# A change to a kernel

A Trainium2 kernel in raw Bass. Each change is traced through the code before it is run; then its result is given, and at the end why.

## The inputs

From the reference program:

~~~python
kernel_name = 'mk_macaron_d1_jaxref_r8_a5b7fc'
~~~

The reference program's inputs, by name, type and shape:

~~~text
L0_attn_x: float32 [1, 1024, 256]
L0_attn_Wq: float32 [256, 256]
L0_attn_Wk: float32 [256, 256]
L0_attn_Wv: float32 [256, 256]
L0_attn_Wo: float32 [256, 256]
L0_attn_norm_w: float32 [256]
L0_ffn_gate_w: float32 [16, 256]
L0_ffn_sgate_w: float32 [1, 256]
L0_ffn_w13: float32 [16, 352, 256]
L0_ffn_w2: float32 [16, 256, 176]
L0_ffn_shared_gate_up_w: float32 [1408, 256]
L0_ffn_shared_down_w: float32 [256, 704]
~~~

## The kernel

This version passes the check below. Parts that the changes do not touch are left out, as marked.

~~~python
from contextlib import ExitStack
import numpy as np
import concourse.bass as bass
from concourse import mybir
F32 = mybir.dt.float32
F32R = mybir.dt.float32r
I32 = mybir.dt.int32
ALU = mybir.AluOpType
ACT = mybir.ActivationFunctionType
AX = mybir.AxisListType
P = 128
N = 1024
D = 256
KD = D // P
HALF = 512
NE, TOPK = 16, 4
FE, FS = 176, 704
GRP = 16
NJ = -(-(NE * FE + FS) // P)
LAST = P // 2
assert NE * FE + FS == (NJ - 1) * P + LAST
NG = NJ * P // GRP
WC = 2 * KD * P + D
NC = NE + 1
NT = N // P
CH = 64
NH = 2
LN_EPS, RMS_EPS = 1e-5, 1e-6
UNITS = 2 * NJ
TURN = 8
NM = UNITS // TURN
LAG = 7
# ... lines 33 to 40 stand in the diff
    shape[axis] = n
    return a.broadcast_to(shape)
def macaron(nc, xT, wffn, wgate, wkqv, woT, normw, consts, out):
    ctx = ExitStack()
    def sb(name, shape, dt=F32):
        return ctx.enter_context(nc.sbuf_tensor(name, shape, dt))
    def sem(name):
        return ctx.enter_context(nc.semaphore(name))
    with ctx:
        ps = ctx.enter_context(nc.psum_tensor("ps", [P, 8, HALF], F32))
        coef_dram = nc.dram_tensor("coef_groups", [NG, N], F32, kind="Internal").ap()
        cst = sb("cst", [P, C_ALL])
        X = sb("X", [P, KD, N])
        XN = sb("XN", [P, KD, N])
        XH = sb("XH", [P, KD, N], F32R)
        XL = sb("XL", [P, KD, N], F32R)
        WR = sb("WR", [P, NJ, WC])
        WH = [sb(f"WH{p}", [P, WC], F32R) for p in range(2)]
        WL = [sb(f"WL{p}", [P, WC], F32R) for p in range(2)]
        WG = sb("WG", [P, KD, NC])
        WA = sb("WA", [P, KD, 3 * D])
        WO = sb("WO", [P, NH, D])
        nw = sb("nw", [P, NH])
        eps_ln = sb("eps_ln", [P, 1])
        eps_rms = sb("eps_rms", [P, 1])
        one = sb("one", [P, 1])
        zeros = sb("zeros", [P, HALF], mybir.dt.bfloat16)
        mean_of = sb("mean_of", [P, P])
        ar = sb("ar", [P, 15 * HALF])
        def area(at, n):
            return ar[:, at:at + n]
        Dv = sb("Dv", [P, NQ, KD, QUART])
        Sq = [area(q * HALF, HALF).rearrange("p (k n) -> p k n", k=KD) for q in range(NQ)]
        Lv = [area(4 * HALF + q * QUART, QUART) for q in range(NQ)]
        Rs = [area(6 * HALF + q * QUART, QUART) for q in range(NQ)]
        STAT_BANK = (4, 6, 5, 7)
        CB = [area(2 * p * HALF, N) for p in range(2)]
        Sg = [area((4 + h) * HALF, HALF) for h in range(2)]
        Hu = [area((6 + i) * HALF, HALF) for i in range(TURN)]
        Hf = [Dv[:, h, :, :].rearrange("p k n -> p (k n)") for h in range(2)]
        HH = [sb(f"HH{h}", [P, HALF], F32R) for h in range(2)]
        HL = [sb(f"HL{h}", [P, HALF], F32R) for h in range(2)]
        lg = sb("lg", [P, NT, NE])
        pe_ = sb("pe_", [P, NT, NE])
        pr = sb("pr", [P, NT, NE])
        m8 = sb("m8", [P, NT, 8])
        t1 = sb("t1", [P, NT])
        t2 = sb("t2", [P, NT])
        sgt = sb("sgt", [P, NT])
        gt = sb("gt", [P, NT, NE])
# ... lines 91 to 120 stand in the diff
        s_cb = [sem(f"s_cb{p}") for p in range(2)]
        s_set = sem("s_set")
        s_mean, s_d, s_sq, s_var, s_ln, s_rs, s_xn, s_xh, s_xl, s_xr = (
            sem(n) for n in "s_mean s_d s_sq s_var s_ln s_rs s_xn s_xh s_xl s_xr".split())
        s_lg, s_lgc, s_ex, s_sgx, s_coef, s_ct, s_cts, s_chain = (
# ... lines 126 to 134 stand in the diff
            if isinstance(v, int) and v <= 0:
                return
            eng.wait_ge(s, v)
        def half(h):
            return slice(h * HALF, (h + 1) * HALF)
        def quarter(q):
            return slice(q * QUART, (q + 1) * QUART)
        def static(x, value=None):
            return isinstance(x, int) and value in (None, x)
        W2 = slice(2 * KD * P, WC)
        def w1(j):
            return slice(0, KD * P) if static(j, NJ - 1) else slice(0, 2 * KD * P)
        def is_last(u):
            return static(u) and u >= UNITS - 2
        def rows(u):
            return slice(P - LAST, P) if is_last(u) else slice(0, P)
        def split_buffers(u, h):
            if static(u) and u >= UNITS - 4:
# ... lines 153 to 159 stand in the diff
                body(m)
            body(last)
        def ffn_turn(f, m, k, split_h, split_w1, split_w2):
            if k % 2 == 0 and not (static(m, NM - 1) and k == TURN - 2) and not (static(m, 0) and k == 0):
                split_w1(f, TURN // 2 * m + k // 2 + 1, (k // 2 + 1) % 2)
            if not static(m, 0) or k >= SPLIT:
                split_h(TURN * m + k - SPLIT, k % 2)
            if k % 2 == 1 and (not static(m, 0) or k >= SPLIT - 1):
# ... lines 168 to 176 left out
        def _(sp):
            def load_w(j, p):
                sp.dma_start(WR[:, bass.ds(j, 1), :], wffn[bass.ds(j, 1), :, :].rearrange("a p n -> p a n")).then_inc(s_wr[p], 16)
            def load_cb(j, p):
                src = coef_dram[bass.ds(j * (P // GRP), P // GRP), :]
                sp.dma_start(CB[p], spread(src, 1, GRP)).then_inc(s_cb[p], 16)
            for q in range(NQ):
                sp.dma_start(X[:, :, quarter(q)], xT[:, :, quarter(q)]).then_inc(s_xin[q], 16)
            sp.dma_start(WG[:, :, :], wgate).then_inc(s_wg, 16)
            for j in range(RUN):
# ... lines 187 to 189 left out
                if j == 1:
                    sp.dma_start(cst[:, :], consts).then_inc(s_cst, 16)
# ... lines 192 to 194 left out
            for f in range(2):
                sp.wait_ge(s_cts, f + 1)
                er = NE * (FE // GRP)
                rows = coef_dram[0:er, :].rearrange("(e r) n -> e r n", r=FE // GRP)
                sp.dma_start(rows, spread(cT[0:NE, :], 1, FE // GRP)).then_inc(s_cg, 16)
                sp.dma_start(coef_dram[er:NG, :].rearrange("(a r) n -> a r n", a=1),
                             spread(cT[NE:NC, :], 1, NG - er)).then_inc(s_cg, 16)
# ... lines 202 to 220 left out
            for q in range(NQ):
                sp.wait_ge(s_xr, 2 * NQ + q + 1)
                sp.dma_start(out[:, :, quarter(q)], X[:, :, quarter(q)]).then_inc(s_out, 16)
            sp.wait_ge(s_out, 16 * NQ)
        @block.tensor
        def _(pe):
            def keep_warm(n, bank):
                for _ in range(n):
                    pe.matmul(ps[:, bank, :], zeros[:, 0:P], zeros[:, :], start=True, stop=True)
            def stat(q, of_squares):
                for k in range(KD):
                    x = Sq[q][:, k, :] if of_squares else X[:, k, quarter(q)]
                    mm = pe.matmul(ps[:, STAT_BANK[q], 0:QUART], mean_of[:, :], x, start=k == 0, stop=k == KD - 1)
                mm.then_inc(s_var if of_squares else s_mean, 1)
            def mean(c, q):
                if c == 0:
                    pe.wait_ge(s_xin[q], 16)
                else:
                    pe.wait_ge(s_xr, NQ * (c - 1) + q + 1)
                stat(q, False)
            def var(c, q):
                pe.wait_ge(s_sq, NQ * c + q + 1)
# ... lines 243 to 254 left out
            def logit(f, t):
                if t == 0 and f == 0:
                    pe.wait_ge(s_wg, 16)
                pe.wait_ge(s_xn, 2 * NQ * f + t * P // QUART + 1)
                for k in range(KD):
                    mm = pe.matmul(ps[:, 0, t * NC:(t + 1) * NC], XN[:, k, t * P:(t + 1) * P], WG[:, k, :],
                                   start=k == 0, stop=k == KD - 1)
                if t == NT - 1:
                    mm.then_inc(s_lg, 1)
            def turn_coefs(f):
# ... lines 265 to 267 left out
                for t in range(NT):
                    mm = pe.transpose(ps[0:NC, 1 + t // 4, (t % 4) * P:(t % 4 + 1) * P], cf[:, t, :], ident)
                mm.then_inc(s_ct, 1)
            def clear(f):
                pe.wait_ge(s_cts, f + 1)
                for bank in range(4):
                    pe.matmul(ps[:, bank, :], zeros[:, 0:P], zeros[:, :], start=True, stop=False, skip_group_check=True)
            def first(f, u, j, p, h):
                if static(u) and u < 2:
                    pe.wait_ge(s_xl, 2 * f * NQ + 2 * h + 2)
# ... lines 278 to 280 left out
                for what, bank, done, freed in layers[:1] if is_last(u) else layers:
                    wait(pe, freed, UNITS * f + u - 1)
                    n = 0
                    for w, x in ((WH, XH), (WH, XL), (WL, XH)):
                        for k in range(KD):
                            col = (what * KD + k) * P
                            mm = pe.matmul(ps[:, bank + h, :], w[p][:, col:col + P], x[:, k, half(h)],
                                           start=n == 0, stop=n == 5)
                            if n == 5:
                                mm.then_inc(done, 1)
                            n += 1
                            if static(u, 0) and 6 * what + n <= NT:
                                logit(f, 6 * what + n - 1)
            def second(f, u, j, p, h, stop):
# ... lines 295 to 298 left out
                if is_last(u):
                    passes = ((WH, hh, slice(0, P)), (WL, hh, rows(u)))
                else:
                    passes = ((WH, hh, slice(0, P)), (WH, hl, slice(0, P)), (WL, hh, slice(0, P)))
                for n, (w, x, r) in enumerate(passes):
                    for k in range(KD):
                        col = 2 * KD * P + k * P
                        mm = pe.matmul(ps[:, 2 * h + k, :], w[p][r, col:col + P], x[r, :], start=False,
                                       stop=stop and n == len(passes) - 1, skip_group_check=True)
                mm.then_inc(s_l2, 1)
            def ffn(f):
                def late(m, k):
                    second(f, TURN * m + k, TURN // 2 * m + k // 2, k // 2 % 2, k % 2,
                           static(m, NM - 1) and k >= TURN - 2)
                def turn(m):
                    for k in range(TURN):
                        first(f, TURN * m + k, TURN // 2 * m + k // 2, k // 2 % 2, k % 2)
                        if static(m, 0) and k == 2:
                            turn_coefs(f)
                        if static(m, 0) and k == LAG:
                            clear(f)
                        if not static(m, 0) or k >= LAG:
                            late(m, k - LAG)
                turns(pe, turn, NM - 1)
                for k in range(TURN - LAG, TURN):
# ... lines 324 to 370 stand in the diff
                    wait(pe, a_sm, t + 1)
                    wait(pe, a_s1, t + 1)
                    wait(pe, a_ow, t)
                    for h in range(NH):
                        pe.matmul(ps[:, 1, h * P:(h + 1) * P], Va[p][:, h * P:(h + 1) * P], SM[p][:, h * P:(h + 1) * P],
# ... lines 376 to 396 stand in the diff
                def product(q):
# ... lines 398 to 404 stand in the diff
                    for d in range(KD):
                        for k in range(NH):
                            mm = pe.matmul(ps[:, Y_BANK[q], d * QUART:(d + 1) * QUART], WO[:, k, d * P:(d + 1) * P],
                                           OT[:, k, quarter(q)], start=k == 0, stop=k == NH - 1)
# ... lines 409 to 434 stand in the diff
                mean(2, 1)
                rms(3)
            for f in range(2):
                norm_stats(2 * f, 2 * f)
                ffn(f)
                if f == 0:
                    norm_stats(1)
                    attention()
        @block.scalar
        def _(act):
            def norm_scale(c):
                def square(q):
                    act.wait_ge(s_d, NQ * c + q + 1)
                    act.activation(Sq[q], Dv[:, q, :, :], ACT.Square).then_inc(s_sq, 1)
                def scale(q):
                    act.wait_ge(s_var, NQ * c + q + 1)
                    act.activation(Lv[q], ps[:, STAT_BANK[q], 0:QUART], ACT.Ln, bias=eps_ln[:, :]).then_inc(s_ln, 1)
                    act.wait_ge(s_ln, NQ * c + q + 1)
                    act.activation(Rs[q], Lv[q], ACT.Exp, scale=-0.5).then_inc(s_rs, 1)
                def high(q):
                    act.wait_ge(s_xn, NQ * c + q + 1)
                    act.activation(XH[:, :, quarter(q)], XN[:, :, quarter(q)], ACT.Copy).then_inc(s_xh, 1)
                for q in range(2):
                    square(q)
                for q in range(2):
                    scale(q)
# ... lines 461 to 463 left out
                if c == 0:
                    split_w1(0, 0, 0)
                for q in range(2, NQ):
                    scale(q)
                for q in range(2, NQ):
                    high(q)
            def split_w(f, j, p, cols, freed, count, done):
                if f == 0:
                    act.wait_ge(s_wr[p], 16 * (j // 2 + 1) if static(j) else 8 * (j - p) + 16)
                wait(act, freed, count)
                w = WR[:, bass.ds(j, 1), cols].rearrange("p a n -> p (a n)")
                act.activation(WH[p][:, cols], w, ACT.Copy).then_inc(done, 1)
            def split_w1(f, j, p):
                split_w(f, j, p, w1(j), s_u, (UNITS - 2) * f + 2 * j - 2, s_w1h)
            def split_w2(f, j, p):
                split_w(f, j, p, W2, s_l2, UNITS * f + 2 * j - 2, s_w2h)
            def router(f):
                split_w1(f, 1, 1)
                act.wait_ge(s_lgc, f + 1)
                act.activation(pe_[:, :, :], lg[:, :, :], ACT.Exp).then_inc(s_ex, 1)
                sgate = ps[:, 0, 0:NT * NC].rearrange("p (t c) -> p t c", c=NC)[:, :, NE]
                act.activation(sgt[:, :], sgate, ACT.Exp, scale=-1.0).then_inc(s_sgx, 1)
            def ffn(f):
                def silu(u, h):
                    wait(act, s_g, UNITS * f + u + 1)
                    wait(act, s_hu, UNITS * f + u - 1)
                    gate = slice(0, LAST) if is_last(u) else rows(u)
                    act.activation(Sg[h][rows(u), :], ps[gate, 4 + h, :], ACT.Silu).then_inc(s_si, 1)
                def high(u, h):
                    wait(act, s_tc, UNITS * f + u + 1)
                    if static(u) and u >= UNITS - 4:
                        wait(act, s_g, UNITS * (f + 1))
                    else:
                        wait(act, s_l2, UNITS * f + u - 1)
                    act.activation(split_buffers(u, h)[0][rows(u), :], Hf[h][rows(u), :], ACT.Copy).then_inc(s_hh, 1)
                def turn(m):
                    for k in range(TURN):
                        if static(m, NM - 1):
                            ffn_turn(f, m, k, high, split_w1, split_w2)
# ... lines 503 to 509 stand in the diff
                ffn_tail(f, high, split_w2)
            def attention():
                for k in range(KD):
                    if k == 0:
                        act.wait_ge(s_l2, UNITS)
                        act.wait_ge(s_wa, 48)
# ... lines 516 to 565 stand in the diff
                def square(q):
                    act.wait_ge(a_ow, NT // NQ * (q + 1))
                    act.activation(Os[q], OT[:, :, quarter(q)], ACT.Square).then_inc(f_sq, 1)
                def rms(q):
                    act.wait_ge(f_ss, q + 1)
# ... lines 571 to 586 stand in the diff
            act.wait_ge(s_set, 1)
            norm_scale(0)
            router(0)
            ffn(0)
            act.preload_act_table_set("natural_log_exp_and_others")
            attention()
            norm_scale(2)
            router(1)
            ffn(1)
        @block.gpsimd
        def _(pool):
            def ffn(f):
                def weigh(m, k):
# ... lines 600 to 604 left out
                    pool.tensor_tensor(Hf[h], Hu[k], CB[p][:, half(h)], ALU.mult).then_inc(s_tc, 1)
                def turn(m):
                    for k in range(TURN):
                        weigh(m, k)
                turn(0)
                with pool.Fori(1, NM) as m:
                    turn(m)
            def attention():
# ... lines 613 to 623 stand in the diff
                turn(0)
                with pool.Fori(1, NT // 2) as m:
                    turn(m)
            ffn(0)
            attention()
            ffn(1)
        @block.vector
        def _(dve):
            chain = [0]
            def link(ins):
                chain[0] += 1
                ins.then_inc(s_chain, 1)
                dve.wait_ge(s_chain, chain[0])
            def over_k(a):
                return spread(a, 1, KD)
            def centre(c, q):
                dve.wait_ge(s_mean, NQ * c + q + 1)
                dve.tensor_tensor(Dv[:, q, :, :], X[:, :, quarter(q)], over_k(ps[:, STAT_BANK[q], 0:QUART]),
                                  ALU.subtract).then_inc(s_d, 1)
            def norm(c, begun=0):
                def scale(q):
                    dve.wait_ge(s_rs, NQ * c + q + 1)
                    dve.wait_ge(s_d, NQ * c + q + 1)
                    dve.tensor_tensor(XN[:, :, quarter(q)], Dv[:, q, :, :], over_k(Rs[q]), ALU.mult).then_inc(s_xn, 1)
                def low(q):
                    dve.wait_ge(s_xh, NQ * c + q + 1)
                    dve.tensor_tensor(XL[:, :, quarter(q)], XN[:, :, quarter(q)], XH[:, :, quarter(q)].bitcast(F32),
                                      ALU.subtract).then_inc(s_xl, 1)
                for q in range(begun, 2):
                    centre(c, q)
                scale(0)
                centre(c, 2)
                scale(1)
# ... lines 657 to 665 left out
            def split_w(f, j, p, cols, high, done):
                wait(dve, high, NJ * f + j + 1)
                w = WR[:, bass.ds(j, 1), cols].rearrange("p a n -> p (a n)")
                dve.tensor_tensor(WL[p][:, cols], w, WH[p][:, cols].bitcast(F32), ALU.subtract).then_inc(done, 1)
            def split_w1(f, j, p):
                split_w(f, j, p, w1(j), s_w1h, s_w1l)
# ... lines 672 to 675 left out
            def hidden(f, m, k):
# ... lines 677 to 682 left out
                dve.tensor_tensor(Hu[k][rows(u), :], ps[rows(u), up, :], Sg[h][rows(u), :], ALU.mult).then_inc(s_hu, 1)
            def router(f):
# ... lines 685 to 699 left out
                dve.tensor_reduce(t1[:, :], gt[:, :, :], AX.X, ALU.add)
                link(dve.tensor_copy(cs[0][:, :, NE:2 * NE], eq[:, :, :]))
                a = 0
                for shift in (1, 2, 4, 8):
                    link(dve.tensor_tensor(cs[1 - a][:, :, NE:2 * NE], cs[a][:, :, NE:2 * NE],
                                           cs[a][:, :, NE - shift:2 * NE - shift], ALU.add))
                    a = 1 - a
                hidden(f, 0, 0)
                link(dve.tensor_tensor(lg[:, :, :], cs[a][:, :, NE:2 * NE], experts(t1[:, :]), ALU.add))
                link(dve.scalar_tensor_tensor(pe_[:, :, :], lg[:, :, :], float(TOPK), eq[:, :, :], ALU.is_le, ALU.mult))
                link(dve.tensor_tensor(gt[:, :, :], gt[:, :, :], pe_[:, :, :], ALU.add))
                dve.tensor_tensor(cf[:, :, 0:NE], pr[:, :, :], gt[:, :, :], ALU.mult)
                dve.wait_ge(s_sgx, f + 1)
                link(dve.tensor_scalar(t2[:, :], sgt[:, :], 1.0, None, ALU.add))
                dve.reciprocal(cf[:, :, NE], t2[:, :]).then_inc(s_coef, 1)
            def ffn(f):
                def low(u, h):
                    wait(dve, s_hh, UNITS * f + u + 1)
                    hh, hl = split_buffers(u, h)
                    to = hh[0:LAST, :] if is_last(u) else hl
                    dve.tensor_tensor(to, Hf[h][rows(u), :], hh[rows(u), :].bitcast(F32), ALU.subtract).then_inc(s_hl, 1)
                def turn(m):
                    for k in range(TURN):
                        if static(m, NM - 1):
                            ffn_turn(f, m, k, low, split_w1, split_w2)
                        if not static(m, 0) or k > 0:
                            hidden(f, m, k)
                        if not static(m, NM - 1):
                            ffn_turn(f, m, k, low, split_w1, split_w2)
                turns(dve, turn, NM - 1)
                ffn_tail(f, low, split_w2)
                for q in range(NQ):
                    h = q // 2
                    dve.wait_ge(s_l2, UNITS * (f + 1) - 1 + h)
                    dve.scalar_tensor_tensor(X[:, :, quarter(q)], ps[:, 2 * h:2 * h + 2, q % 2 * QUART:(q % 2 + 1) * QUART], 0.5,
# ... lines 735 to 773 stand in the diff
                        ins.then_inc((a_s1, a_st)[c], 1)
# ... lines 775 to 795 stand in the diff
                    y = ps[:, Y_BANK[q], :].rearrange("p (k n) -> p k n", k=KD)
                    dve.tensor_tensor(Yr[q], y, over_k(Or[q]), ALU.mult).then_inc(f_t, 1)
                    dve.wait_ge(f_t, q + 1)
                    dve.tensor_tensor(X[:, :, quarter(q)], X[:, :, quarter(q)], Yr[q], ALU.add).then_inc(s_xr, 1)
                    if q >= 2:
                        centre(2, q - 2)
            dve.memset(mean_of[:, :], 1.0 / D)
            dve.memset(zeros[:, :], 0.0)
            dve.memset(eps_ln[:, :], LN_EPS)
            dve.memset(eps_rms[:, :], RMS_EPS)
            dve.memset(one[:, :], 1.0).then_inc(s_set, 1)
            for a in range(2):
                dve.memset(cs[a][:, :, 0:NE], 0.0)
                dve.memset(SM[a][:, :], 0.0)
            link(dve.memset(ST[0][:, :, :], 0.0))
# ... lines 811 to 817 left out
def layout(inputs):
    a = {k: np.asarray(v) for k, v in inputs.items()}
    def tiles(w):
        return np.ascontiguousarray(w.reshape(-1, P, w.shape[1]).transpose(1, 0, 2))
    w13, w2 = a["L0_ffn_w13"], a["L0_ffn_w2"]
    sgu, sd = a["L0_ffn_shared_gate_up_w"], a["L0_ffn_shared_down_w"]
    pad = np.zeros((NJ * P - NE * FE - FS, D), w13.dtype)
    gate = np.concatenate([w13[:, :FE].reshape(-1, D), sgu[:FS], pad])
    up = np.concatenate([w13[:, FE:].reshape(-1, D), sgu[FS:], pad])
    down = np.concatenate([w2.transpose(0, 2, 1).reshape(-1, D), sd.T, pad])
    w = np.empty((NJ, P, WC), w13.dtype)
    gate[-P + LAST:] = up[-P:-P + LAST]
    down[-P + LAST:] = down[-P:-P + LAST]
    for i, m in enumerate((gate, up)):
        part = m.reshape(NJ, P, KD, P).transpose(0, 3, 2, 1)
        w[:, :, i * KD * P:(i + 1) * KD * P] = part.reshape(NJ, P, KD * P)
    w[:, :, 2 * KD * P:] = down.reshape(NJ, P, D)
    s, t = np.arange(P)[:, None], np.arange(P)[None, :]
    same = s // CH == t // CH
    tri = (same & (s <= t)).astype(np.float32)
    c = np.zeros((P, C_ALL), np.float32)
# ... lines 839 to 845 stand in the diff
        "wgate": tiles(np.concatenate([a["L0_ffn_gate_w"], a["L0_ffn_sgate_w"]]).T),
        "wkqv": tiles(np.concatenate([a["L0_attn_Wk"], a["L0_attn_Wq"], a["L0_attn_Wv"]]).T),
        "woT": tiles(a["L0_attn_Wo"].T),
        "normw": np.ascontiguousarray(a["L0_attn_norm_w"].reshape(NH, P).T),
        "consts": c,
    }
def kernel(**inputs):
    import concourse.bacc as bacc
# ... lines 854 to 857 left out
    out = nc.dram_tensor("out_t", (P, KD, N), F32, kind="ExternalOutput").ap()
# ... lines 859 to 861 left out
    return np.ascontiguousarray(y.transpose(2, 1, 0).reshape(1, N, D))
~~~

## The check

Each version is built for the chip and then run in the instruction-level simulator with its race detector on. The run must end, and the outputs must be finite and agree with the reference within bounds. A version can fail by a data race, a semaphore race, a deadlock, NaN or inf, wrong values, a read of memory that it has not written, or a refusal by the build. The simulator fills memory that was never written with NaN and refuses most reads of bytes that still belong to an earlier tile.

## Change 1, to the kernel above

~~~diff
--- before.py
+++ after.py
@@ -33,8 +33,8 @@
 SPLIT = LAG - 1
 RUN = 8
 NQ, QUART = 4, N // 4
-C_ID, C_TRI, C_CHUNK = 0, 128, 384
-C_ALL = 386
+C_ID, C_TRI = 0, 128
+C_ALL = 384
 def spread(a, axis, n):
     a = a.unsqueeze(axis)
     shape = list(a.shape)
@@ -91,30 +91,31 @@
         eq = sb("eq", [P, NT, NE])
         cs = [sb(f"cs{i}", [P, NT, 2 * NE]) for i in range(2)]
         cf = sb("cf", [P, NT, NC])
-        cT = sb("cT", [NC, N])
-        GQ = area(0, 8 * HALF).rearrange("p (t n) -> p t n", t=NT)
-        VV = area(8 * HALF, 4 * HALF).rearrange("p (t n) -> p t n", t=NT)
-        E1 = [area(12 * HALF + p * D, D) for p in range(2)]
-        E2 = [area(13 * HALF + p * D, D) for p in range(2)]
-        Su = area(14 * HALF, D).rearrange("p (h n) -> p h n", h=NH)
-        Ga = sb("Ga", [P, D])
-        Ka = [sb(f"Ka{p}", [P, D]) for p in range(2)]
-        QKT = [Dv[:, p, :, :].rearrange("p k (i n) -> p (k i) n", n=P) for p in range(2)]
-        Va = [Dv[:, 2, p, :] for p in range(2)]
-        La = [Dv[:, 3, p, :] for p in range(2)]
+        scratch = sb("scratch", [P, N])
+        cT = scratch[0:NC, :]
+        A = area(0, 2 * N).rearrange("p (h n) -> p h n", h=NH)
+        K = area(2 * N, 2 * N).rearrange("p (h n) -> p h n", h=NH)
+        Q = area(4 * N, 2 * N).rearrange("p (h n) -> p h n", h=NH)
+        E1 = XN
+        V = Dv.rearrange("p q k n -> p (q k) n")
+        ones = scratch[:, 0:QUART]
+        Kg = [area(12 * HALF + p * D, D).rearrange("p (h n) -> p h n", h=NH) for p in range(2)]
+        Qd = [area(13 * HALF + p * D, D).rearrange("p (h n) -> p h n", h=NH) for p in range(2)]
+        Kt = [area(14 * HALF + p * D, D) for p in range(2)]
+        Va = [sb(f"Va{p}", [P, D]) for p in range(2)]
+        Su = sb("Su", [P, NH, P])
         DC = [sb(f"DC{p}", [P, NH, 2]) for p in range(2)]
         SM = [sb(f"SM{p}", [P, NH * P]) for p in range(2)]
         ST = [sb(f"ST{i}", [P, NH, P]) for i in range(4)]
         OT = XN
-        Os = [area(q * HALF, HALF).rearrange("p (k n) -> p k n", k=NH) for q in range(NQ)]
-        Ol = [area(8 * HALF + q * QUART, QUART) for q in range(NQ)]
-        Or = [area(10 * HALF + q * QUART, QUART) for q in range(NQ)]
-        Yr = [area((4 + q) * HALF, HALF).rearrange("p (k n) -> p k n", k=KD) for q in range(2)] + [Dv[:, q, :, :] for q in (2, 3)]
-        SS_BANK, Y_BANK = (6, 0, 7, 1), (4, 5, 3, 2)
+        Os = [a.rearrange("p (k n) -> p k n", k=NH) for a in
+              (scratch[:, HALF:2 * HALF], scratch[:, 0:HALF], area(0, HALF), area(HALF, HALF))]
+        Ol = [area(10 * HALF + q * QUART, QUART) for q in range(NQ)]
+        Or = [area(2 * HALF + q * QUART, QUART) for q in range(NQ)]
+        Yr = [area(at * HALF, HALF).rearrange("p (k n) -> p k n", k=KD) for at in (4, 5, 8, 9)]
+        SS_BANK, Y_BANK = (0, 6, 7, 1), (4, 5, 3, 2)
         ident = cst[:, C_ID:C_ID + P]
-        tri = cst[:, C_TRI:C_TRI + P]
         tri2 = cst[:, C_TRI:C_TRI + NH * P].bitcast(I32)
-        chunk = cst[:, C_CHUNK:C_CHUNK + 2]
         s_xin = [sem(f"s_xin{q}") for q in range(NQ)]
         s_cst, s_wg, s_wa, s_out, s_cg = (sem(n) for n in ("s_cst", "s_wg", "s_wa", "s_out", "s_cg"))
         s_wr = [sem(f"s_wr{p}") for p in range(2)]
@@ -126,9 +127,10 @@
             sem(n) for n in "s_lg s_lgc s_ex s_sgx s_coef s_ct s_cts s_chain".split())
         s_w1h, s_w1l, s_w2h, s_w2l, s_g, s_u, s_si, s_hu, s_tc, s_hh, s_hl, s_l2 = (
             sem(n) for n in "s_w1h s_w1l s_w2h s_w2l s_g s_u s_si s_hu s_tc s_hh s_hl s_l2".split())
-        a_wh, a_wl, a_kq, a_z, a_sg, a_v, a_q, a_g, a_L, a_ex, a_b, a_e, a_dc, a_k, a_qk, a_va, a_c, a_qkT, a_kv, a_sm, \
-            a_su, a_s1, a_st, a_o, a_ow, a_wo = (sem("a_" + n) for n in (
-                "wh wl kq z sg v q g L ex b e dc k qk va c qkT kv sm su s1 st o ow wo").split())
+        a_wh, a_wl, a_kp, a_qp, a_sk, a_sq, a_q, a_wo = (sem("a_" + n) for n in "wh wl kp qp sk sq q wo".split())
+        a_ones, a_g, a_L, a_f, a_A, a_e = (sem("a_" + n) for n in "ones g L f A e".split())
+        a_vp, a_v, a_va, a_qk, a_c, a_kt, a_dc, a_sc, a_kv, a_sm, a_su, a_s1, a_st, a_o, a_ow = (
+            sem("a_" + n) for n in "vp v va qk c kt dc sc kv sm su s1 st o ow".split())
         f_sq, f_ss, f_ln, f_r, f_y, f_t = (sem("f_" + n) for n in "sq ss ln r y t".split())
         block = ctx.enter_context(nc.Block())
         def wait(eng, s, v):
@@ -153,7 +155,7 @@
                 return [a[:, u % 2, half(u // 2 % 2)] for a in (XH, XL)]
             return [a[h][:, :] for a in (HH, HL)]
         def kv_bank(c):
-            return (ps[:, 2, NH * P:2 * NH * P] if c == 0 else ps[:, 7, 0:NH * P]).rearrange("p (h n) -> p h n", h=NH)
+            return ps[:, 6 + c, 0:NH * P].rearrange("p (h n) -> p h n", h=NH)
         def turns(eng, body, last):
             body(0)
             with eng.Fori(1, last) as m:
@@ -324,47 +326,52 @@
                     late(NM - 1, k)
             def attention():
                 pe.wait_ge(a_wl, KD)
+                def project(h, e, cols, bank, done):
+                    n = 0
+                    for w, x in ((WH, XH), (WH, XL), (WL, XH)):
+                        for k in range(KD):
+                            mm = pe.matmul(ps[:, bank + 2 * h + e, :], w[k][:, cols + e * P:cols + (e + 1) * P], x[:, k, half(h)],
+                                           start=n == 0, stop=n == 5)
+                            n += 1
+                    mm.then_inc(done, 1)
+                for cols, bank, done in ((0, 0, a_kp), (D, 4, a_qp)):
+                    for h in range(2):
+                        pe.wait_ge(s_xl, NQ + 2 * h + 2)
+                        for e in range(NH):
+                            project(h, e, cols, bank, done)
                 for t in range(NT):
-                    p, q = t % 2, t * P // QUART
-                    tile = slice(t * P, (t + 1) * P)
-                    pe.wait_ge(s_xl, NQ + q + 1)
-                    for bank, cols, done, freed in ((0, slice(0, 2 * D), a_kq, a_q), (2, slice(2 * D, 3 * D), a_z, a_v)):
-                        wait(pe, freed, t - 1)
-                        n = 0
-                        for x, w in ((XH, WH), (XL, WH), (XH, WL)):
-                            for k in range(KD):
-                                mm = pe.matmul(ps[:, bank + p, 0:cols.stop - cols.start], x[:, k, tile], w[k][:, cols],
-                                               start=n == 0, stop=n == 5)
-                                n += 1
-                        mm.then_inc(done, 1)
-                keep_warm(12, 4)
-                pe.wait_ge(a_q, NT)
+                    if t == 0:
+                        pe.wait_ge(a_sk, 4)
+                    wait(pe, a_v, t - 3)
+                    n = 0
+                    for x, w in ((XH, WH), (XL, WH), (XH, WL)):
+                        for k in range(KD):
+                            mm = pe.matmul(ps[:, t % 4, 0:D], x[:, k, t * P:(t + 1) * P], w[k][:, 2 * D:3 * D],
+                                           start=n == 0, stop=n == 5)
+                            n += 1
+                    mm.then_inc(a_vp, 1)
+                pe.wait_ge(a_q, 4)
+                keep_warm(24, 4)
                 pe.wait_ge(a_v, NT)
-                def sums(t, p):
-                    wait(pe, a_L, t + 1)
-                    wait(pe, a_dc, t)
-                    pe.matmul(ps[:, 6, 0:D], tri, La[p], start=True, stop=True)
+                def turn_k(t, p):
+                    wait(pe, a_qk, t + 1)
+                    wait(pe, a_kt, t)
                     for h in range(NH):
-                        mm = pe.matmul(ps[:, 0, 2 * h:2 * h + 2], La[p][:, h * P:(h + 1) * P], chunk, start=True, stop=True)
-                    mm.then_inc(a_b, 1)
-                def turn_qk(t, p):
-                    wait(pe, a_qk, t + 1)
-                    wait(pe, a_qkT, t)
-                    for i, src in enumerate((E1, E2)):
-                        for h in range(NH):
-                            mm = pe.transpose(ps[:, 3, (2 * i + h) * P:(2 * i + h + 1) * P], src[p][:, h * P:(h + 1) * P], ident)
+                        mm = pe.transpose(ps[:, 3, h * P:(h + 1) * P], Kg[p][:, h, :], ident)
                     mm.then_inc(a_c, 1)
                 def scores(t, p):
-                    wait(pe, a_qkT, t + 1)
+                    wait(pe, a_sm, t)
+                    for h in range(NH):
+                        mm = pe.matmul(ps[:, 2, h * P:(h + 1) * P], Kg[p][:, h, :], Qd[p][:, h, :], start=True, stop=True)
+                    mm.then_inc(a_sc, 1)
+                def kv(t, p):
+                    wait(pe, a_kt, t + 1)
+                    wait(pe, a_va, t + 1)
                     wait(pe, a_st, t)
-                    for h in range(NH):
-                        pe.matmul(ps[:, 2, h * P:(h + 1) * P], QKT[p][:, 2 + h, :], QKT[p][:, h, :], start=True, stop=True)
-                def kv(t, p):
-                    wait(pe, a_va, t + 1)
                     for h in range(NH):
                         for c in range(2):
                             r = slice(c * CH, (c + 1) * CH)
-                            mm = pe.matmul(kv_bank(c)[:, h, :], E2[p][r, h * P:(h + 1) * P],
+                            mm = pe.matmul(kv_bank(c)[:, h, :], Kt[p][r, h * P:(h + 1) * P],
                                            Va[p][r, h * P:(h + 1) * P], start=True, stop=True)
                     mm.then_inc(a_kv, 1)
                 def outputs(t, p):
@@ -376,21 +383,15 @@
                                   start=True, stop=False, skip_group_check=True)
                         for c in range(2):
                             mm = pe.matmul(ps[:, 1, h * P + c * CH:h * P + (c + 1) * CH], ST[2 * p + c][:, h, :],
-                                           QKT[p][:, h, c * CH:(c + 1) * CH], start=False, stop=c == 1, skip_group_check=True)
+                                           Qd[p][:, h, c * CH:(c + 1) * CH], start=False, stop=c == 1, skip_group_check=True)
                     mm.then_inc(a_o, 1)
                 def step(t, p):
-                    sums(t, p)
-                    if static(t, 0):
-                        keep_warm(8, 4)
                     if not static(t, 0):
-                        turn_qk(t - 1, 1 - p)
-                    if static(t, 1):
-                        keep_warm(0, 4)
-                    if not static(t, 0) and not static(t, 1):
-                        outputs(t - 2, p)
+                        kv(t - 1, 1 - p)
+                    turn_k(t, p)
+                    scores(t, p)
                     if not static(t, 0):
-                        scores(t - 1, 1 - p)
-                        kv(t - 1, 1 - p)
+                        outputs(t - 1, 1 - p)
                 def turn(m):
                     for p in range(2):
                         step(2 * m + p, p)
@@ -398,7 +399,7 @@
                     if q == 0:
                         pe.wait_ge(a_wo, 1)
                     if q == 2:
-                        pe.wait_ge(a_qkT, NT)
+                        pe.wait_ge(a_kt, NT)
                     if q == 3:
                         pe.wait_ge(a_st, NT)
                     pe.wait_ge(a_ow, NT // NQ * (q + 1))
@@ -409,26 +410,23 @@
                     mm.then_inc(f_y, 1)
                 def rms(q):
                     pe.wait_ge(f_sq, q + 1)
-                    if q == 0:
-                        pe.wait_ge(a_dc, NT)
-                    if q == 2:
+                    if q == 1:
                         pe.wait_ge(a_st, NT)
+                    if q == 3:
+                        pe.wait_ge(a_ow, NT)
                     for k in range(NH):
                         mm = pe.matmul(ps[:, SS_BANK[q], 0:QUART], mean_of[:, :], Os[q][:, k, :], start=k == 0, stop=k == NH - 1)
                     mm.then_inc(f_ss, 1)
                 turn(0)
                 with pe.Fori(1, NT // 2) as m:
                     turn(m)
-                turn_qk(NT - 1, 1)
+                kv(NT - 1, 1)
                 product(0)
-                outputs(NT - 2, 0)
+                outputs(NT - 1, 1)
                 product(1)
-                scores(NT - 1, 1)
-                kv(NT - 1, 1)
                 rms(0)
                 rms(1)
                 product(2)
-                outputs(NT - 1, 1)
                 rms(2)
                 mean(2, 0)
                 product(3)
@@ -503,7 +501,7 @@
                         silu(TURN * m + k, k % 2)
                         if static(m, 0) and k == 2:
                             act.wait_ge(s_ct, f + 1)
-                            act.activation(cT[:, :], ps[0:NC, 1:3, :], ACT.Copy).then_inc(s_cts, 1)
+                            act.activation(cT, ps[0:NC, 1:3, :], ACT.Copy).then_inc(s_cts, 1)
                         if not static(m, NM - 1):
                             ffn_turn(f, m, k, high, split_w1, split_w2)
                 turns(act, turn, NM - 1)
@@ -516,50 +514,58 @@
                     act.activation(WH[k][:, :], WA[:, k, :], ACT.Copy).then_inc(a_wh, 1)
                 norm_scale(1)
                 act.preload_act_table(ACT.Sigmoid)
-                for t in range(NT):
-                    act.wait_ge(a_kq, t + 1)
-                    act.activation(GQ[:, t, :], ps[:, t % 2, :], ACT.Sigmoid).then_inc(a_sg, 1)
-                    act.wait_ge(a_z, t + 1)
-                    act.activation(VV[:, t, :], ps[:, 2 + t % 2, 0:D], ACT.Copy).then_inc(a_v, 1)
+                for to, bank, done, out_done in ((A, 0, a_kp, a_sk), (Q, 4, a_qp, a_sq)):
+                    for h in range(2):
+                        for e in range(NH):
+                            act.wait_ge(done, 2 * h + e + 1)
+                            act.activation(to[:, e, half(h)], ps[:, bank + 2 * h + e, :], ACT.Sigmoid).then_inc(out_done, 1)
                 act.preload_act_table_set("natural_log_exp_and_others")
+                def values(t):
+                    act.wait_ge(a_vp, t + 1)
+                    act.activation(V[:, t, :], ps[:, t % 4, 0:D], ACT.Copy).then_inc(a_v, 1)
+                def logs(q):
+                    g = A[:, :, quarter(q)]
+                    act.wait_ge(a_sk, 4)
+                    act.activation(g, g, ACT.Exp, scale=-1.0).then_inc(a_g, 1)
+                    act.wait_ge(a_g, q + 1)
+                    act.activation(g, g, ACT.Ln, bias=one[:, :]).then_inc(a_L, 1)
+                    act.wait_ge(a_L, q + 1)
+                    act.activation(K[:, :, quarter(q)], g, ACT.Exp, scale=-1.0).then_inc(a_f, 1)
+                def decays(q):
+                    act.wait_ge(a_A, q + 1)
+                    a = A[:, :, quarter(q)]
+                    act.activation(E1[:, :, quarter(q)], a, ACT.Exp, scale=-1.0)
+                    act.activation(a, a, ACT.Exp).then_inc(a_e, 1)
+                logs(0)
+                logs(1)
+                for t in range(4):
+                    values(t)
+                for q in range(NQ):
+                    decays(q)
+                    if q < 2:
+                        logs(q + 2)
+                        values(2 * q + 4)
+                        values(2 * q + 5)
                 split_w1(1, 0, 0)
-                def logs(t, p):
-                    g = GQ[:, bass.ds(t, 1), 0:D].rearrange("p a n -> p (a n)")
-                    if static(t, 0):
-                        act.wait_ge(a_sg, NT)
-                    act.activation(Ga[:, :], g, ACT.Exp, scale=-1.0).then_inc(a_g, 1)
-                    wait(act, a_g, t + 1)
-                    wait(act, a_b, t - 1)
-                    act.activation(La[p], Ga[:, :], ACT.Ln, bias=one[:, :]).then_inc(a_L, 1)
-                    wait(act, a_L, t + 1)
-                    wait(act, a_qk, t - 1)
-                    act.activation(Ka[p][:, :], La[p], ACT.Exp, scale=-1.0).then_inc(a_ex, 1)
-                def decays(t, p):
-                    wait(act, a_b, t + 1)
-                    wait(act, a_c, t - 1)
-                    wait(act, a_kv, t - 1)
-                    act.activation(E2[p], ps[:, 6, 0:D], ACT.Exp)
-                    act.activation(E1[p], ps[:, 6, 0:D], ACT.Exp, scale=-1.0).then_inc(a_e, 1)
-                    wait(act, a_st, t - 1)
-                    act.activation(DC[p][:, :, :], ps[:, 0, 0:4].rearrange("p (h c) -> p h c", h=NH), ACT.Exp,
-                                   scale=-1.0).then_inc(a_dc, 1)
                 def turned(t, p):
                     wait(act, a_c, t + 1)
-                    wait(act, a_o, t - 1)
-                    act.activation(QKT[p], ps[:, 3, :].rearrange("p (i n) -> p i n", i=4), ACT.Copy).then_inc(a_qkT, 1)
+                    wait(act, a_kv, t - 1)
+                    act.activation(Kt[p], ps[:, 3, 0:D], ACT.Copy).then_inc(a_kt, 1)
+                def chunk_decays(t, p):
+                    wait(act, a_st, t - 1)
+                    ends = E1[:, :, bass.ts(t, P)].rearrange("p h (c n) -> p h c n", n=CH)[:, :, :, CH - 1]
+                    act.activation(DC[p][:, :, :], ends, ACT.Copy).then_inc(a_dc, 1)
                 def outputs(t):
                     wait(act, a_o, t + 1)
                     o = ps[:, 1, 0:NH * P].rearrange("p (h n) -> p h n", h=NH)
                     act.activation(OT[:, :, bass.ts(t, P)], o, ACT.Copy).then_inc(a_ow, 1)
                 def step(t, p):
+                    if static(t, 0):
+                        act.wait_ge(a_e, NQ)
+                    turned(t, p)
+                    chunk_decays(t, p)
                     if not static(t, 0):
-                        turned(t - 1, 1 - p)
-                    if not static(t, NT):
-                        decays(t, p)
-                    if not static(t, 0) and not static(t, 1):
-                        outputs(t - 2)
-                    if not static(t, NT) and not static(t, NT - 1):
-                        logs(t + 1, 1 - p)
+                        outputs(t - 1)
                 def turn(m):
                     for p in range(2):
                         step(2 * m + p, p)
@@ -571,16 +577,14 @@
                     act.activation(Ol[q], ps[:, SS_BANK[q], 0:QUART], ACT.Ln, bias=eps_rms[:, :]).then_inc(f_ln, 1)
                     act.wait_ge(f_ln, q + 1)
                     act.activation(Or[q], Ol[q], ACT.Exp, scale=-0.5).then_inc(f_r, 1)
-                logs(0, 0)
                 turns(act, turn, NT // 2 - 1)
                 square(0)
-                turned(NT - 1, 1)
-                outputs(NT - 2)
                 square(1)
+                act.wait_ge(a_qk, NT)
                 square(2)
-                rms(0)
                 outputs(NT - 1)
                 square(3)
+                rms(0)
                 for q in range(1, NQ):
                     rms(q)
             act.preload_act_table_set("natural_log_exp_and_others")
@@ -613,11 +617,14 @@
                 for k in range(KD):
                     pool.wait_ge(a_wh, k + 1)
                     pool.tensor_tensor(WL[k][:, :], WA[:, k, :], WH[k][:, :].bitcast(F32), ALU.subtract).then_inc(a_wl, 1)
+                pool.memset(ones, 1.0).then_inc(a_ones, 1)
+                pool.wait_ge(a_ones, 1)
+                pool.memset(ones.rearrange("p (c n) -> p c n", n=CH)[:, :, 0], 0.0).then_inc(a_ones, 1)
                 def stage(t, p):
                     if static(t, 0):
                         pool.wait_ge(a_v, NT)
                     wait(pool, a_o, t - 1)
-                    pool.tensor_copy(Va[p], VV[:, bass.ds(t, 1), :].rearrange("p a n -> p (a n)")).then_inc(a_va, 1)
+                    pool.tensor_copy(Va[p][:, :], V[:, bass.ds(t, 1), :].rearrange("p a n -> p (a n)")).then_inc(a_va, 1)
                 def turn(m):
                     for p in range(2):
                         stage(2 * m + p, p)
@@ -735,39 +742,41 @@
                                              X[:, :, quarter(q)], ALU.mult, ALU.add).then_inc(s_xr, 1)
             def attention():
                 norm(1)
-                for t in range(NT):
-                    dve.wait_ge(a_sg, t + 1)
-                    dve.tensor_tensor(GQ[:, t, D:2 * D], ps[:, t % 2, D:2 * D], GQ[:, t, D:2 * D], ALU.mult).then_inc(a_q, 1)
+                for i in range(4):
+                    h, e = i // 2, i % 2
+                    dve.wait_ge(a_sq, i + 1)
+                    dve.tensor_tensor(Q[:, e, half(h)], ps[:, 4 + i, :], Q[:, e, half(h)], ALU.mult).then_inc(a_q, 1)
                 for k in range(NH):
                     ins = dve.tensor_scalar(WO[:, k, :], WO[:, k, :], nw[:, k:k + 1], None, ALU.mult)
                 ins.then_inc(a_wo, 1)
-                split_w1(1, 0, 0)
-                def keys(t, p):
-                    wait(dve, a_ex, t + 1)
-                    dve.tensor_scalar(Ka[p][:, :], Ka[p][:, :], -1.0, 1.0, ALU.mult, ALU.add).then_inc(a_k, 1)
+                dve.wait_ge(a_ones, 2)
+                for q in range(NQ):
+                    dve.wait_ge(a_f, q + 1)
+                    f = K[:, :, quarter(q)]
+                    dve.tensor_scalar(f, f, -1.0, 1.0, ALU.mult, ALU.add)
+                    for h in range(NH):
+                        a = A[:, h, quarter(q)]
+                        ins = dve.tensor_tensor_scan(a, ones, a, 0.0, ALU.mult, ALU.add)
+                    ins.then_inc(a_A, 1)
+                dve.wait_ge(a_A, NQ)
+                dve.wait_ge(a_q, 4)
                 def decayed(t, p):
-                    if static(t, 0):
-                        dve.wait_ge(a_q, NT)
-                    wait(dve, a_k, t + 1)
-                    wait(dve, a_e, t + 1)
-                    q = GQ[:, bass.ds(t, 1), D:2 * D].rearrange("p a n -> p (a n)")
-                    dve.tensor_tensor(E1[p], q, E1[p], ALU.mult)
-                    dve.tensor_tensor(E2[p], Ka[p][:, :], E2[p], ALU.mult).then_inc(a_qk, 1)
-                def states(t, p, between=None):
+                    dve.wait_ge(a_e, 1 if static(t, 0) else NQ)
+                    wait(dve, a_o, t - 1)
+                    dve.tensor_tensor(Qd[p], Q[:, :, bass.ts(t, P)], E1[:, :, bass.ts(t, P)], ALU.mult)
+                    dve.tensor_tensor(Kg[p], K[:, :, bass.ts(t, P)], A[:, :, bass.ts(t, P)], ALU.mult).then_inc(a_qk, 1)
+                def masked(t, p):
+                    dve.copy_predicated(SM[p][:, :], tri2, ps[:, 2, 0:NH * P]).then_inc(a_sm, 1)
+                def states(t, p):
                     wait(dve, a_st, t)
-                    wait(dve, a_o, t - 1)
                     wait(dve, a_kv, t + 1)
                     for c in range(2):
-                        dve.tensor_tensor(Su, ST[2 * p + c][:, :, :], kv_bank(c), ALU.add).then_inc(a_su, 1)
-                        if c == 0:
-                            dve.copy_predicated(SM[p][:, :], tri2, ps[:, 2, 0:NH * P]).then_inc(a_sm, 1)
-                        elif between:
-                            between()
+                        dve.tensor_tensor(Su[:, :, :], ST[2 * p + c][:, :, :], kv_bank(c), ALU.add).then_inc(a_su, 1)
                         wait(dve, a_su, 2 * t + c + 1)
+                        if c == 1 and not static(t, NT - 1):
+                            wait(dve, a_sc, t + 2)
                         if c == 0:
                             wait(dve, a_dc, t + 1)
-                        if c == 1:
-                            wait(dve, a_o, t)
                         to = ST[(2 * p + c + 1) % 4]
                         for h in range(NH):
                             ins = dve.tensor_scalar(to[:, h, :], Su[:, h, :], DC[p][:, h, c:c + 1], None, ALU.mult)
@@ -775,21 +784,21 @@
                         if c == 0:
                             wait(dve, a_s1, t + 1)
                 def step(t, p):
-                    def following():
-                        if not static(t, NT) and not static(t, NT - 1):
-                            keys(t + 1, 1 - p)
+                    if not static(t, 0):
+                        states(t - 1, 1 - p)
+                    if static(t, 0):
+                        dve.wait_ge(a_sc, 1)
                     if not static(t, NT):
-                        decayed(t, p)
-                    if static(t, 0):
-                        following()
-                    else:
-                        states(t - 1, 1 - p, following)
+                        masked(t, p)
+                    if not static(t, NT) and not static(t, NT - 1):
+                        decayed(t + 1, 1 - p)
                 def turn(m):
                     for p in range(2):
                         step(2 * m + p, p)
-                keys(0, 0)
+                decayed(0, 0)
                 turns(dve, turn, NT // 2 - 1)
                 step(NT, 0)
+                split_w1(1, 0, 0)
                 for q in range(NQ):
                     dve.wait_ge(f_y, q + 1)
                     dve.wait_ge(f_r, q + 1)
@@ -839,7 +848,6 @@
     c[:, C_ID:C_ID + P] = np.eye(P)
     c[:, C_TRI:C_TRI + P] = tri
     c[:, C_TRI + P:C_TRI + 2 * P] = tri
-    c[:, C_CHUNK:C_CHUNK + 2] = s // CH == np.arange(2)[None, :]
     return {
         "xT": tiles(a["L0_attn_x"][0].T),
         "wffn": w,
~~~

### Trace

1. Hunks in order.
- Constants lose `C_CHUNK`, and `C_ALL` becomes 384.
- Buffers are remapped. `scratch` holds `cT`, `ones`, `Os[0]` and `Os[1]`. `A`, `K` and `Q` cover `ar` 0:6144, and `Kg`, `Qd`, `Kt` cover 6144:7680. `E1` and `OT` are both `XN`; `V` is `Dv`; `Va` and `Su` get their own space. The `Or`, `Ol`, `Yr` and `SS_BANK` maps change.
- The `a_` semaphores are renamed, and kv banks become 6 and 7.
- PE: `project` for K and Q, V per tile, `turn_k`, `scores`, `kv`, `outputs` one step behind, and a new tail.
- ACT: sigmoids, `logs`, `values`, `decays` per quarter, `chunk_decays`, a new tail.
- Pool: `ones`, and `Va` copies from `V`.
- DVE: a scan replaces the triangular matmul; `masked`, `states` and `decayed` are re-ordered; `split_w1` moves later.

2. Space and names. Removed: `cT` 4 KiB, `Ga` 1 KiB, `Ka` 2 KiB. Added: `scratch` 4 KiB, `Va` 2 KiB, `Su` 1 KiB. The sums are equal, and `cst` shrinks. Semaphores grow by three. `Dv.rearrange("p q k n -> p (q k) n")` is called on the tensor itself and merges adjacent dims into [P, 8, 256], which is a legal view.

3. Is the arithmetic the same? `project` uses weights `[128, 128]` as lhsT and `x[:, k, half(h)]` as rhs, giving [feature, 512 tokens], one bank. Before, L = ln(1+exp(-g)) was summed within 64-token chunks by `tri`. Now `tensor_tensor_scan(a, ones, a, 0.0, ALU.mult, ALU.add)` gives state = ones*state + a, with `ones` zero at each multiple of 64. A quarter is 4 chunks, so an initial 0 is right. `E1` = exp(-b), `A` = exp(b), and `DC` takes `E1` at column 63 of each chunk, the old exp(-sum). `scores` gives [s, t] for `tri2`; `Kt` is [token, feature] for `kv`. All agree.

4. Are the first writes into reused `ar` ordered? `A[:, 0, half(0)]` lands on `Sq[0]`, and `A[:, 1, half(0)]` on `Sq[2]`, while only `s_xl` NQ+2 is known. `Sq[2]` is read by PE's `var(1, 2)`, issued ahead of the projection; matmuls complete in order, so `a_kp` covers it. `K` falls on `Lv` and `Rs`; its writer waits `a_sk` 4, which needs all four `s_xl` quarters, after DVE read `Rs`. `Q` on old `Hu` follows `s_l2` UNITS.

5. `ones`: Pool writes 1.0, waits `a_ones` 1, writes the zeros; DVE waits 2. Does this hit the `cT` DMA of f=0? The `CB` loads that Pool consumed come from the finished coefficient copy, though the SP wait on `s_cg` is among lines left out. Later `Os[1]` overwrites `ones` after ACT passed `a_A` 4. `cT` for f=1 is written after ACT's `f_ss` waits, so PE has read `Os`.

6. ACT prologue against DVE: DVE takes `a_sq` 1..4, then scan q waits `a_f` q+1. ACT does logs 0 and 1, values 0..3, decays(0) (`a_A` 1), logs(2), values 4 and 5, decays(1), logs(3), values 6 and 7, then decays 2 and 3. PE's V tile 4 waits `a_v` 1, tile 7 waits 4; both are available. No cycle. Banks 0..3 wait `a_sk` 4, and bank 4's `keep_warm` waits `a_q` 4.

7. In-place ACT chains: `a_g` and `a_L` are waited between dependent operations, and `act.wait_ge(a_e, NQ)` precedes `chunk_decays`. `E1` writes over `XN` come after `s_xl` 8, so DVE's `low` has read it.

8. `E1` and `OT` share bytes. Can OT tile t-1 overwrite E1 before use? `outputs(t - 1)` on ACT waits `a_o` t. That needs the scores and therefore `decayed(t-1)`; `chunk_decays(t-1)`'s `a_dc` t is waited by DVE in `states(t-1)` before it makes `a_s1` t, which PE's `outputs(t-1)` waits before `a_o` t. Other tiles are disjoint columns.

9. Loop by hand.
- t=0: DVE decayed(0) makes `a_qk` 1. PE turn_k(0), scores(0) make `a_sc` 1. DVE masked(0) makes `a_sm` 1, then decayed(1) makes `a_qk` 2.
- t=1: PE kv(0) needs `a_kt` 1 and `a_va` 1, then turn_k(1), scores(1) (`a_sc` 2), outputs(0) (`a_s1` 1). DVE states(0) c=0 makes `a_s1` 1; c=1 waits `a_sc` 2, which does not depend on c=1. Then masked(1), and decayed(2) waits `a_o` 1, from outputs(0).
- t=4: kv(3) waits `a_st` 3, turn_k(4) waits `a_qk` 5 and `a_kt` 4, and decayed(5) waits `a_o` 4 from outputs(3) in the same PE step.
- t=7 and drain: states(7) skips `a_sc` 9, which would never come, by `not static(t, NT - 1)`; `kv(NT - 1, 1)` gives `a_kv` 8.

10. The removed `wait(dve, a_o, t)` guarded `ST[(2 * p + 2) % 4]`, read by outputs(t-1). kv(t) is issued in PE step t+1, after outputs(t-1) in step t, so `wait(dve, a_kv, t + 1)` covers it. `ST[2p+1]` and `SM[p]`, read by outputs(t-2), are covered by decayed(t)'s `a_o` t-1, earlier on DVE. `Su` is guarded by `a_su`, `a_s1` and `a_st`.

11. PSUM in the loop: bank 2 is refilled after `a_sm` t, bank 3 after `a_kt` t, bank 1 after `a_ow` t, banks 6/7 after `a_st` t. The PSUM page of the Trainium skill says two engines, or two different row tiles, on one bank raise a collision; the two 64-row halves of `kv` go to banks 6 and 7 separately. `Kt[p]` waits `a_kv` t-1, `DC[p]` waits `a_st` t-1, and `Va[p]` waits `a_o` t-1: each is two tiles back.

12. Tail. rms(0) uses bank 0, idle since `a_v` 8; banks 6/7 wait `a_st` 8; bank 1 waits `a_ow` 8. Product banks 3 and 2 wait `a_kt` 8 and `a_st` 8. ACT's square(2) over `A` waits `a_qk` 8. mean(2, 1) reuses bank 6 after `s_xr` NQ+2, which follows `f_r` 2, so ACT has read rms(1). PE reaches mean(2, 0) only after rms(2); ACT by then can run rms(0), and DVE adds q=0. No cycle. `Yr` on K and Q and `Or` on A follow all decayed reads; `Sq[2]` over `Or` waits centre(2, 2), after all adds.

13. The moved `split_w1`: ACT writes `WH[0]` after values(7), so after `a_vp` 8, the last projection. DVE writes `WL[0]` after `s_w1h`, which follows that.

14. No open fault remains. The riskiest access is the c=1 write into `ST` without its old `a_o` wait, closed by `wait(dve, a_kv, t + 1)` and PE order. The remaining doubt is the builder's handling of the new scan and views. The forecast is a pass.

Verdict before the run: it passes the check (chance of passing: 80 in 100).

### Result

The version passed the check.

## Why change 1 passed

A near version failed with a data race:

~~~text
PsumBankConflict: PSUM bank conflict (core 0): PE WRITE(ps) and the earlier DVE READ(ps) both use PSUM bank 2, partitions 0-31, and nothing orders them: the earlier instruction is DVE instruction #256 and engine PE is only synchronized with DVE instructions through #255.
Prior Instruction I-3503 : DVE CopyPredicated wait:S[a_sc]>=1 out=[dt.float32@SM0_set:[[256, 128], [1, 256]]] in=[dt.int32@cst_set+128:[[384, 128], [1, 256]], dt.float32@ps_set+1024:[[4096, 128], [1, 256]]]  update:S[a_sm]++1
[cut]
~~~

From that version to this one (the hunks that bear on the fault; 7 others are left out):

~~~diff
--- before.py
+++ after.py
@@ -156,5 +156,5 @@
             return [a[h][:, :] for a in (HH, HL)]
         def kv_bank(c):
-            return (ps[:, 2, NH * P:2 * NH * P] if c == 0 else ps[:, 7, 0:NH * P]).rearrange("p (h n) -> p h n", h=NH)
+            return ps[:, 6 + c, 0:NH * P].rearrange("p (h n) -> p h n", h=NH)
         def turns(eng, body, last):
             body(0)
@@ -361,5 +361,5 @@
                     mm.then_inc(a_c, 1)
                 def scores(t, p):
-                    wait(pe, a_st, t - 1)
+                    wait(pe, a_sm, t)
                     for h in range(NH):
                         mm = pe.matmul(ps[:, 2, h * P:(h + 1) * P], Kg[p][:, h, :], Qd[p][:, h, :], start=True, stop=True)
@@ -386,10 +387,10 @@
                     mm.then_inc(a_o, 1)
                 def step(t, p):
+                    if not static(t, 0):
+                        kv(t - 1, 1 - p)
                     turn_k(t, p)
-                    if not static(t, 0) and not static(t, 1):
-                        outputs(t - 2, p)
                     scores(t, p)
                     if not static(t, 0):
-                        kv(t - 1, 1 - p)
+                        outputs(t - 1, 1 - p)
                 def turn(m):
                     for p in range(2):
@@ -786,15 +785,12 @@
                             wait(dve, a_s1, t + 1)
                 def step(t, p):
-                    def scores():
+                    if not static(t, 0):
+                        states(t - 1, 1 - p)
+                    if static(t, 0):
+                        dve.wait_ge(a_sc, 1)
+                    if not static(t, NT):
                         masked(t, p)
-                    def following():
+                    if not static(t, NT) and not static(t, NT - 1):
                         decayed(t + 1, 1 - p)
-                    if static(t, 0):
-                        following()
-                        dve.wait_ge(a_sc, 1)
-                        scores()
-                    else:
-                        states(t - 1, 1 - p, (None if static(t, NT) else scores,
-                                              None if static(t, NT) or static(t, NT - 1) else following))
                 def turn(m):
                     for p in range(2):
~~~

The easiest place to break is PSUM bank 2, which PE refills with scores while DVE's `copy_predicated` may still be reading it. The PSUM page's rule decides: two engines may not access one bank and quadrant at the same time, so an order is needed. Here `scores` begins with `wait(pe, a_sm, t)`, and `a_sm` is incremented by `masked` itself.

The near version had `wait(pe, a_st, t - 1)`, which demands nothing for scores(1). Its DVE ran `following()`, that is decayed(1), before masked(0). turn_k(1) waits `a_qk` 2, which proves DVE only through decayed(1). That fits the message: PE is synchronized through #255, while #256 is the CopyPredicated that waits `S[a_sc]>=1`.

The message does not name the PE instruction. Likely it is scores(1), since the near step issued `scores(t, p)` before `kv(t - 1, 1 - p)`. The near `kv_bank(0)` also lay in bank 2, at `NH * P:2 * NH * P`; the near `kv` is not printed, so whether kv(0) waited on masked(0) is not shown. Now kv goes to `ps[:, 6 + c, 0:NH * P]`, and `masked(t, p)` precedes `decayed(t + 1, 1 - p)`, so scores are bank 2's only writer inside the loop.

On a chip. No chip run of this version is shown, and a pass in the simulator leaves that open.

The trace in hindsight. Step 11 decided it: "bank 2 is refilled after `a_sm` t", with kv placed in banks 6 and 7; the near run confirms that this order is needed. Recounted: 7 KiB removed and 7 KiB added; `a_` semaphores 26 to 29; `a_sc` 9 would indeed never come; kv(3) waits `a_st` 3. Step 14 names the `ST` write as the riskiest access; the near message points at bank 2 instead. Step 5 rested partly on left-out `s_cg` waits. The pass settles, in the simulator, step 14's doubt about the builder's handling of the scan and the views.

To carry over. When matmuls refill a PSUM bank that another engine reads, check that what the refill waits for proves that read complete, such as the reader's own semaphore or that of a later compute instruction on the reader's engine, and that reordering the reader's engine has not left the proof on an earlier instruction. Check too whether a second matmul shares that bank at other columns.
